# A longer directly computed key/value prologue, looser pacing of the row gathers, later edge-direction preparation, and a shortened last gather

A Trainium2 kernel in raw Bass, reviewed for correctness before it was run.

## The reference

~~~python
import numpy as np
import jax
import jax.numpy as jnp
def _softmax(x, axis=-1):
    return jax.nn.softmax(x, axis=axis)
def _gelu(x):
    return jax.nn.gelu(x, approximate=True)
def _silu(x):
    return jax.nn.silu(x)
def _sigmoid(x):
    return jax.nn.sigmoid(x)
def _layernorm(x, axis=-1, eps=1e-05):
    m = jnp.mean(x, axis=axis, keepdims=True)
    v = jnp.var(x, axis=axis, keepdims=True)
    return (x - m) / jnp.sqrt(v + eps)
def _scatter_add(tgt, idx, src, axis=0):
    return tgt.at[idx].add(src)
def _segment_sum(src, seg, n):
    return jax.ops.segment_sum(src, seg, n)
kernel_name = 'mk_gnn_resnorm_d2_gnn_r32_6c8cea'
def setup_inputs(seed: int=0):
    np.random.seed(seed)
    _w = jnp.asarray
    def _rec_inputs():
        import jax
        import jax.numpy as jnp
        _gk = jax.random.key(seed)
        x = -0.0003713 + 1 * jax.random.normal(jax.random.fold_in(_gk, 1), (3125, 128), jnp.float32)
        _s = jax.random.randint(jax.random.fold_in(_gk, 2), (50000,), 0, 3125, jnp.int32)
        _d = jax.random.randint(jax.random.fold_in(_gk, 3), (50000,), 0, 3125, jnp.int32)
        _loop = jnp.arange(3125, dtype=jnp.int32)
        src = jnp.concatenate([_s, _d, _loop])
        dst = jnp.concatenate([_d, _s, _loop])
        _o = jnp.argsort(dst, stable=True)
        src = src[_o]
        dst = dst[_o]
        edge_attr_3 = -0.000451519 + 1.00018 * jax.random.normal(jax.random.fold_in(_gk, 12), (103125, 3), jnp.float32)
        edge_weight = jax.random.uniform(jax.random.fold_in(_gk, 14), (103125,), jnp.float32, 0.0, 0.999998)
        return (x, src, dst, edge_attr_3, edge_weight)
    x, src, dst, edge_attr_3, edge_weight = _rec_inputs()
    def _L0_gnn_setup():
        import jax, jax.numpy as jnp
        import numpy as np
        N = 3125
        E = 15625
        D = 128
        H = 4
        C = 32
        HID = 512
        EPS = 1e-05
        def _layer_norm(x, w, b):
            mu = jnp.mean(x, axis=-1, keepdims=True)
            var = jnp.mean(jnp.square(x - mu), axis=-1, keepdims=True)
            return (x - mu) * jax.lax.rsqrt(var + EPS) * w + b
        def _transformer_conv(x, src, dst, Wq, bq, Wk, bk, Wv, bv, Wskip, bskip):
            q = (x @ Wq.T + bq).reshape(N, H, C)
            k = (x @ Wk.T + bk).reshape(N, H, C)
            v = (x @ Wv.T + bv).reshape(N, H, C)
            alpha = jnp.sum(q[dst] * k[src], axis=-1) / np.sqrt(C)
            m = jax.ops.segment_max(alpha, dst, num_segments=N)
            e = jnp.exp(alpha - m[dst])
            z = jax.ops.segment_sum(e, dst, num_segments=N)
            a = e / z[dst]
            msg = a[:, :, None] * v[src]
            out = jax.ops.segment_sum(msg, dst, num_segments=N)
            return out.reshape(N, H * C) + x @ Wskip.T + bskip
        key = jax.random.key(seed)
        ks = jax.random.split(key, 16)
        s = 1.0 / np.sqrt(D)
        inp = {'x': jax.random.normal(ks[0], (N, D), dtype=jnp.float32), 'edge_index': jax.random.randint(ks[1], (2, E), 0, N, dtype=jnp.int64), 'Wq': jax.random.normal(ks[2], (D, D), dtype=jnp.float32) * s, 'bq': jnp.zeros((D,), jnp.float32), 'Wk': jax.random.normal(ks[3], (D, D), dtype=jnp.float32) * s, 'bk': jnp.zeros((D,), jnp.float32), 'Wv': jax.random.normal(ks[4], (D, D), dtype=jnp.float32) * s, 'bv': jnp.zeros((D,), jnp.float32), 'Wskip': jax.random.normal(ks[5], (D, D), dtype=jnp.float32) * s, 'bskip': jnp.zeros((D,), jnp.float32), 'Wout': jax.random.normal(ks[6], (D, D), dtype=jnp.float32) * s, 'bout': jnp.zeros((D,), jnp.float32), 'ln1_w': jnp.ones((D,), jnp.float32), 'ln1_b': jnp.zeros((D,), jnp.float32), 'ln2_w': jnp.ones((D,), jnp.float32), 'ln2_b': jnp.zeros((D,), jnp.float32), 'W1': jax.random.normal(ks[7], (HID, D), dtype=jnp.float32) * s, 'b1': jnp.zeros((HID,), jnp.float32), 'W2': jax.random.normal(ks[8], (D, HID), dtype=jnp.float32) * (1.0 / np.sqrt(HID)), 'b2': jnp.zeros((D,), jnp.float32)}
        return inp
    _L0_gnn_all = _L0_gnn_setup()
    _L0_gnn_in = {k: v for k, v in _L0_gnn_all.items() if k in ('Wq', 'bq', 'Wk', 'bk', 'Wv', 'bv', 'Wskip', 'bskip', 'Wout', 'bout', 'ln1_w', 'ln1_b', 'W1', 'b1', 'W2', 'b2', 'ln2_w', 'ln2_b')}
    del _L0_gnn_all
    def _L1_gnn_setup():
        import jax, jax.numpy as jnp
        import numpy as np
        N = 50000
        E = 25000
        MUL = 32
        NB = 8
        R_MAX = 1.0
        AVG = 16.0
        SQ3 = 3.0 ** 0.5
        def _radial_embedding(r):
            x = jnp.clip(r / R_MAX, 0.0, 1.0)
            centers = jnp.arange(NB, dtype=jnp.float32) / (NB - 1)
            sigma = 1.0 / (NB - 1)
            emb = jnp.exp(-0.5 * ((x[:, None] - centers[None, :]) / sigma) ** 2)
            emb = emb * NB ** 0.5 * (r <= R_MAX).astype(jnp.float32)[:, None]
            return emb
        key = jax.random.key(seed)
        k = jax.random.split(key, 12)
        inp = {'node_feats': jax.random.normal(k[0], (N, 4 * MUL), dtype=jnp.float32), 'edge_vec': jax.random.normal(k[1], (E, 3), dtype=jnp.float32), 'edge_length': jax.random.uniform(k[2], (E,), dtype=jnp.float32), 'senders': jax.random.randint(k[3], (E,), 0, N, dtype=jnp.int32), 'receivers': jax.random.randint(k[4], (E,), 0, N, dtype=jnp.int32), 'num_nodes': N, 'W_up0': jax.random.normal(k[5], (MUL, MUL), dtype=jnp.float32), 'W_up1': jax.random.normal(k[6], (MUL, MUL), dtype=jnp.float32), 'mlp_w0': jax.random.normal(k[7], (NB, 64), dtype=jnp.float32) / NB ** 0.5, 'mlp_b0': jnp.zeros((64,), dtype=jnp.float32), 'mlp_w1': jax.random.normal(k[8], (64, 64), dtype=jnp.float32) / 8.0, 'mlp_b1': jnp.zeros((64,), dtype=jnp.float32), 'mlp_w2': jax.random.normal(k[9], (64, 4 * MUL), dtype=jnp.float32) / 8.0, 'mlp_b2': jnp.zeros((4 * MUL,), dtype=jnp.float32), 'W_out0': jax.random.normal(k[10], (2 * MUL, MUL), dtype=jnp.float32), 'W_out1': jax.random.normal(k[11], (2 * MUL, MUL), dtype=jnp.float32)}
        return inp
    _L1_gnn_all = _L1_gnn_setup()
    _L1_gnn_in = {k: v for k, v in _L1_gnn_all.items() if k in ('W_up0', 'W_up1', 'mlp_w0', 'mlp_b0', 'mlp_w1', 'mlp_b1', 'mlp_w2', 'mlp_b2', 'W_out0', 'W_out1')}
    del _L1_gnn_all
    return {'x': x, 'src': src, 'dst': dst, 'edge_attr_3': edge_attr_3, 'edge_weight': edge_weight, 'L0_gnn_Wq': _L0_gnn_in['Wq'], 'L0_gnn_bq': _L0_gnn_in['bq'], 'L0_gnn_Wk': _L0_gnn_in['Wk'], 'L0_gnn_bk': _L0_gnn_in['bk'], 'L0_gnn_Wv': _L0_gnn_in['Wv'], 'L0_gnn_bv': _L0_gnn_in['bv'], 'L0_gnn_Wskip': _L0_gnn_in['Wskip'], 'L0_gnn_bskip': _L0_gnn_in['bskip'], 'L0_gnn_Wout': _L0_gnn_in['Wout'], 'L0_gnn_bout': _L0_gnn_in['bout'], 'L0_gnn_ln1_w': _L0_gnn_in['ln1_w'], 'L0_gnn_ln1_b': _L0_gnn_in['ln1_b'], 'L0_gnn_W1': _L0_gnn_in['W1'], 'L0_gnn_b1': _L0_gnn_in['b1'], 'L0_gnn_W2': _L0_gnn_in['W2'], 'L0_gnn_b2': _L0_gnn_in['b2'], 'L0_gnn_ln2_w': _L0_gnn_in['ln2_w'], 'L0_gnn_ln2_b': _L0_gnn_in['ln2_b'], 'L1_gnn_W_up0': _L1_gnn_in['W_up0'], 'L1_gnn_W_up1': _L1_gnn_in['W_up1'], 'L1_gnn_mlp_w0': _L1_gnn_in['mlp_w0'], 'L1_gnn_mlp_b0': _L1_gnn_in['mlp_b0'], 'L1_gnn_mlp_w1': _L1_gnn_in['mlp_w1'], 'L1_gnn_mlp_b1': _L1_gnn_in['mlp_b1'], 'L1_gnn_mlp_w2': _L1_gnn_in['mlp_w2'], 'L1_gnn_mlp_b2': _L1_gnn_in['mlp_b2'], 'L1_gnn_W_out0': _L1_gnn_in['W_out0'], 'L1_gnn_W_out1': _L1_gnn_in['W_out1']}
def reference(x, src, dst, edge_attr_3, edge_weight, L0_gnn_Wq, L0_gnn_bq, L0_gnn_Wk, L0_gnn_bk, L0_gnn_Wv, L0_gnn_bv, L0_gnn_Wskip, L0_gnn_bskip, L0_gnn_Wout, L0_gnn_bout, L0_gnn_ln1_w, L0_gnn_ln1_b, L0_gnn_W1, L0_gnn_b1, L0_gnn_W2, L0_gnn_b2, L0_gnn_ln2_w, L0_gnn_ln2_b, L1_gnn_W_up0, L1_gnn_W_up1, L1_gnn_mlp_w0, L1_gnn_mlp_b0, L1_gnn_mlp_w1, L1_gnn_mlp_b1, L1_gnn_mlp_w2, L1_gnn_mlp_b2, L1_gnn_W_out0, L1_gnn_W_out1):
    import jax
    import jax.numpy as jnp
    def _L0_gnn_ref(x, Wq, bq, Wk, bk, Wv, bv, Wskip, bskip, Wout, bout, ln1_w, ln1_b, W1, b1, W2, b2, ln2_w, ln2_b, edge_index):
        import jax, jax.numpy as jnp
        import numpy as np
        N = 3125
        E = 15625
        D = 128
        H = 4
        C = 32
        HID = 512
        EPS = 1e-05
        def _layer_norm(x, w, b):
            mu = jnp.mean(x, axis=-1, keepdims=True)
            var = jnp.mean(jnp.square(x - mu), axis=-1, keepdims=True)
            return (x - mu) * jax.lax.rsqrt(var + EPS) * w + b
        def _transformer_conv(x, src, dst, Wq, bq, Wk, bk, Wv, bv, Wskip, bskip):
            q = (x @ Wq.T + bq).reshape(N, H, C)
            k = (x @ Wk.T + bk).reshape(N, H, C)
            v = (x @ Wv.T + bv).reshape(N, H, C)
            alpha = jnp.sum(q[dst] * k[src], axis=-1) / np.sqrt(C)
            m = jax.ops.segment_max(alpha, dst, num_segments=N)
            e = jnp.exp(alpha - m[dst])
            z = jax.ops.segment_sum(e, dst, num_segments=N)
            a = e / z[dst]
            msg = a[:, :, None] * v[src]
            out = jax.ops.segment_sum(msg, dst, num_segments=N)
            return out.reshape(N, H * C) + x @ Wskip.T + bskip
        src = edge_index[0]
        dst = edge_index[1]
        conv = _transformer_conv(x, src, dst, Wq, bq, Wk, bk, Wv, bv, Wskip, bskip)
        out1 = conv @ Wout.T + bout
        out2 = _layer_norm(out1 + x, ln1_w, ln1_b)
        h = jax.nn.relu(out2 @ W1.T + b1)
        out3 = h @ W2.T + b2
        out4 = _layer_norm(out3 + out2, ln2_w, ln2_b)
        return out4
    def _L1_gnn_ref(node_feats, edge_vec, edge_length, senders, receivers, num_nodes, W_up0, W_up1, mlp_w0, mlp_b0, mlp_w1, mlp_b1, mlp_w2, mlp_b2, W_out0, W_out1):
        import jax, jax.numpy as jnp
        import numpy as np
        N = 50000
        E = 25000
        MUL = 32
        NB = 8
        R_MAX = 1.0
        AVG = 16.0
        SQ3 = 3.0 ** 0.5
        def _radial_embedding(r):
            x = jnp.clip(r / R_MAX, 0.0, 1.0)
            centers = jnp.arange(NB, dtype=jnp.float32) / (NB - 1)
            sigma = 1.0 / (NB - 1)
            emb = jnp.exp(-0.5 * ((x[:, None] - centers[None, :]) / sigma) ** 2)
            emb = emb * NB ** 0.5 * (r <= R_MAX).astype(jnp.float32)[:, None]
            return emb
        f32 = jnp.float32
        rhat = edge_vec / (jnp.linalg.norm(edge_vec, axis=-1, keepdims=True) + 1e-12)
        Y1 = SQ3 * rhat
        emb = _radial_embedding(edge_length)
        h = jax.nn.silu(emb @ mlp_w0 + mlp_b0)
        h = jax.nn.silu(h @ mlp_w1 + mlp_b1)
        w = (h @ mlp_w2 + mlp_b2).reshape(-1, 4, MUL)
        s = node_feats[:, :MUL]
        v = node_feats[:, MUL:].reshape(-1, MUL, 3)
        xs = s @ W_up0 / f32(MUL) ** 0.5
        xv = jnp.einsum('nmc,mk->nkc', v, W_up1) / f32(MUL) ** 0.5
        ss = xs[senders]
        vv = xv[senders]
        m0 = w[:, 0] * ss
        m1 = w[:, 1][:, :, None] * ss[:, :, None] * Y1[:, None, :]
        m2 = w[:, 2][:, :, None] * vv
        m3 = w[:, 3] * (jnp.einsum('emc,ec->em', vv, Y1) / SQ3)
        mid_s = jnp.concatenate([m0, m3], axis=1)
        mid_v = jnp.concatenate([m1, m2], axis=1)
        msg_s = jax.ops.segment_sum(mid_s, receivers, num_segments=num_nodes)
        msg_v = jax.ops.segment_sum(mid_v, receivers, num_segments=num_nodes)
        out_s = msg_s @ W_out0 / f32(2 * MUL) ** 0.5
        out_v = jnp.einsum('nmc,mk->nkc', msg_v, W_out1) / f32(2 * MUL) ** 0.5
        out = jnp.concatenate([out_s, out_v.reshape(-1, 3 * MUL)], axis=1)
        return out / max(AVG, 1e-08)
    edge_index = jnp.stack([src, dst])
    x = _layernorm(x + _L0_gnn_ref(x, L0_gnn_Wq, L0_gnn_bq, L0_gnn_Wk, L0_gnn_bk, L0_gnn_Wv, L0_gnn_bv, L0_gnn_Wskip, L0_gnn_bskip, L0_gnn_Wout, L0_gnn_bout, L0_gnn_ln1_w, L0_gnn_ln1_b, L0_gnn_W1, L0_gnn_b1, L0_gnn_W2, L0_gnn_b2, L0_gnn_ln2_w, L0_gnn_ln2_b, edge_index), axis=-1)
    x = _layernorm(x + _L1_gnn_ref(x, edge_attr_3, edge_weight, src, dst, 3125, L1_gnn_W_up0, L1_gnn_W_up1, L1_gnn_mlp_w0, L1_gnn_mlp_b0, L1_gnn_mlp_w1, L1_gnn_mlp_b1, L1_gnn_mlp_w2, L1_gnn_mlp_b2, L1_gnn_W_out0, L1_gnn_W_out1), axis=-1)
    return x
_drawn_inputs = setup_inputs
def setup_inputs(seed=0):
    import zlib
    import numpy as np
    out = dict(_drawn_inputs(seed))
    spreads = {'L0_gnn_bq': (0.0, 0.8),
     'L0_gnn_bk': (0.0, 0.8),
     'L0_gnn_bv': (0.0, 0.1),
     'L0_gnn_bskip': (0.0, 0.1),
     'L0_gnn_bout': (0.0, 0.1),
     'L0_gnn_ln1_w': (1.0, 0.2),
     'L0_gnn_ln1_b': (0.0, 0.1),
     'L0_gnn_b1': (0.0, 0.1),
     'L0_gnn_b2': (0.0, 0.1),
     'L0_gnn_ln2_w': (1.0, 0.2),
     'L0_gnn_ln2_b': (0.0, 0.1),
     'L1_gnn_mlp_b0': (0.0, 0.531),
     'L1_gnn_mlp_b1': (0.0, 0.314),
     'L1_gnn_mlp_b2': (0.0, 0.1)}
    factors = {}
    for name, (base, spread) in spreads.items():
        noise = np.random.default_rng([zlib.crc32(name.encode()), seed]).standard_normal(out[name].shape)
        drawn = base * np.exp(spread * noise) if base else spread * noise
        out[name] = jnp.asarray(drawn.astype(out[name].dtype))
    for name, factor in factors.items():
        out[name] = (out[name] * factor).astype(out[name].dtype)
    return out
~~~

## The kernel before

This version passed the check below.

Parts that the change does not touch are left out, as marked.

~~~python
from contextlib import ExitStack
import concourse.bass as bass
from concourse import mybir
import numpy as np
P = 128
F32 = mybir.dt.float32
BF16 = mybir.dt.bfloat16
I32 = mybir.dt.int32
U32 = mybir.dt.uint32
ALU = mybir.AluOpType
ACT = mybir.ActivationFunctionType
AX = mybir.AxisListType
ET = mybir.EngineType
N, E, D, H, C, HID = 3125, 103125, 128, 4, 32, 512
EPS = 1e-5
NB = 8
QT = 4
QC = QT * P
NQ = -(-E // (P * QT))
NT = NQ * QT
BQ = 8
BT = BQ * QT
STARTS = [*range(0, 193, BQ), 197]
STOPS = STARTS[1:] + [NQ]
BATCHES = len(STARTS)
RING = 16
HOTS = 4
TURNS = 3
RELS = 4
QWINS = 6
CHAIN = 4
XQ = 4
LAG = BQ + CHAIN
NODE_TILES = -(-(N + P) // P)
NW = NODE_TILES * P
TABLE_TILES = -(-N // P)
CT = 4
CW = CT * P
CUTS = [0, 1, 5, 9, 13, 17, 21, 24, 25]
NCH = len(CUTS) - 1
GE = NT * P // 16
EC = 256
EMB_STEPS = -(-GE // EC)
REAL = -(-E // P)
HS = BT + 1
BIG = 1e38
assert NQ % 2 == 0 and H * BT == P and NT * P >= E and 4 * NT <= NW
assert all(0 < e - s <= BQ for s, e in zip(STARTS, STOPS)) and QT * (NQ - 1) < REAL
K_ID, K_IOTA, K_NEGB, K_LN, K_EPS, K_NEGP = 0, 128, 256, 257, 258, 259
K_N = 260
V_BSKIP, V_BOUT, V_L1W, V_L1B, V_L2W, V_L2B, V_B2, V_B1, V_MB0, V_MB1 = 0, 1, 2, 3, 4, 5, 6, 7, 11, 12
V_N = 13
W_SKIP, W_OUT, W_1, W_2, W_UP, W_M1, W_OA, W_OB, W_M0, W_M2 = 0, 128, 256, 768, 1280, 1408, 1536, 1664, 1792, 1920
W_N = 2176
def batch_of(q):
    return max(b for b in range(BATCHES) if STARTS[b] <= q)
def steps_at(q):
    for b in range(BATCHES):
        if 0 <= q - STOPS[b] < CHAIN:
            return b, [n for n in (2 * (q - STOPS[b]), 2 * (q - STOPS[b]) + 1) if n < 7]
    return None, []
def bank_free(b):
    return STARTS[b - 1]
def shorter(b):
    return STOPS[b] - STARTS[b] < (STOPS[b - 2] - STARTS[b - 2] if b >= 2 else BQ)
def pads_to(b):
    return sum(shorter(i) for i in range(b + 1))
def emb_step(q, at):
    i, rest = divmod(q - at, 7)
    return i if rest == 0 and 0 <= i < EMB_STEPS else None
def real_tiles(q):
    return range(min(QT, REAL - QT * q))
DOUBLES = (198, 200)
def weigh_slots():
    slots, slot = [], 0
    while len(slots) < NQ:
        for _ in range(2 if slot in DOUBLES or slot >= NQ else 1):
            j = len(slots)
            if j < NQ and slot >= STOPS[batch_of(j)] + CHAIN:
                slots.append(slot)
        slot += 1
    return slots
WEIGH_SLOTS = weigh_slots()
def weigh_slot(j):
    return WEIGH_SLOTS[j]
LAST_SLOT = weigh_slot(NQ - 1) + 3
assert all(weigh_slot(STARTS[b - 1] - 1) <= STOPS[b] for b in range(2, BATCHES))
SUMS = 4
SKIPS = [*range(4, 11)]
XROWS = [*range(36, 64, 2)]
# ... lines 91 to 94 left out
def build(nc, a, out):
    with ExitStack() as ctx:
        def sb(name, shape, dt=F32):
            return ctx.enter_context(nc.sbuf_tensor(name, shape, dt))
        def sem(name):
            return ctx.enter_context(nc.semaphore(name))
        def slot_sems(name, n):
            return [sem(f"{name}{i}") for i in range(n)]
        def dram(name, shape, dt=F32):
            return nc.dram_tensor(name, shape, dt, kind="Internal").ap()
        q_tab = dram("q_tab", [NW, D])
        kv_tab = dram("kv_tab", [TABLE_TILES * P, 2 * D])
        up_tab = dram("up_tab", [TABLE_TILES * P, D])
        r_far = dram("r_far", [NT * P])
        emb_rows = dram("emb_rows", [NB, NT * P])
        rel_far = dram("rel_far", [NT * P], BF16)
        consts = sb("consts", [P, K_N])
        vecs = sb("vecs", [P, V_N])
# ... lines 113 to 157 left out
        ps = ctx.enter_context(nc.psum_tensor("ps", [P, 8, 512], F32))
# ... lines 159 to 206 left out
        MA = hotf[:, 0:2 * QC].rearrange("p (b t f) -> p b t f", b=2, t=QT)
        MB = hotf[:, 2 * QC:4 * QC].rearrange("p (b t f) -> p b t f", b=2, t=QT)
# ... lines 209 to 215 left out
        def qrows(q):
            i = q % QWINS
            return qwin[:, i] if i < 4 else exb[:, i - 4]
        ld = {k: sem("ld_" + k) for k in ("w", "graph", "const", "src", "r", "attr", "weights", "lanes", "dense", "rows")}
        xt_mm, xt_sb, xkv_mm, xkv_sb = sem("xt_mm"), sem("xt_sb"), sem("xkv_mm"), sem("xkv_sb")
        far_in, emb_out = slot_sems("far_in", 2), slot_sems("emb_out", 2)
        ld_x = slot_sems("ld_x", 4)
        rel_ready, r_ready, r_out, emb_sq, emb_ready, pad_ready = (
            sem("rel_ready"), sem("r_ready"), sem("r_out"), sem("emb_sq"), sem("emb_ready"), sem("pad_ready"))
        rel_out, res_ready, row_sum = sem("rel_out"), sem("res_ready"), sem("row_sum")
        yprep, bprep, b2_in, const_ready, rows_ready = sem("yprep"), sem("bprep"), sem("b2_in"), sem("const_ready"), sem("rows_ready")
        kv_mm, kv_sb, kv_out, q_mm, q_sb, q_out = (
            sem("kv_mm"), sem("kv_sb"), sem("kv_out"), sem("q_mm"), sem("q_sb"), sem("q_out"))
        rows_in, q_in, rel_in = slot_sems("rows_in", RING), slot_sems("q_in", QWINS), slot_sems("rel_in", RELS)
        square_ready, hot_ready, squareT_ready, hotT_ready = sem("square_ready"), sem("hot_ready"), sem("squareT_ready"), sem("hotT_ready")
        qe_ready, prod_ready, score_ready = sem("qe_ready"), sem("prod_ready"), sem("score_ready")
# ... lines 232 to 255 left out
        pairs = [range(2 * g, min(2 * g + 2, TABLE_TILES)) for g in range(-(-TABLE_TILES // 2))]
        fours = [range(4 * g, min(4 * g + 4, NODE_TILES)) for g in range(-(-NODE_TILES // 4))]
        assert len(fours) == 7
        def chunk_tiles(j):
            return range(CUTS[j], CUTS[j + 1])
# ... lines 261 to 266 left out
        def gathers_to(q):
            return 16 * sum(len(real_tiles(i)) for i in range(q % RING, q + 1, RING))
        def tile_cols(t):
            return slice(t * P, (t + 1) * P)
# ... lines 271 to 273 left out
            return ((4, 5), (3, 6))[g % 2]
        def adds_before(j):
            return 1 + QT * j + len([s for s in STARTS[1:] if s < j])
        block = ctx.enter_context(nc.Block())
        @block.sync
        def _(sp):
            sp.dma_start(src_col[:], a["src_col"]).then_inc(ld["src"], 16)
            sp.dma_start(wqkv[:], a["wqkv"]).then_inc(ld["w"], 16)
            sp.dma_start(bqkv[:], a["bqkv"].partition_broadcast(P)).then_inc(ld["w"], 16)
            for j in range(4):
                cs = slice(j * NW // 4, (j + 1) * NW // 4)
                sp.dma_start(xT[:, cs], a["xT"][:, cs]).then_inc(ld_x[j], 16)
            sp.wait_ge(rel_ready, 1)
            sp.dma_start(rel_far.rearrange("(p n) -> p n", p=P), rel_rows).then_inc(rel_out, 16)
            for g, tiles in enumerate(fours):
                sp.wait_ge(q_sb, g + 1)
                sp.dma_start(q_tab[tiles[0] * P:(tiles[-1] + 1) * P, :].rearrange("(t p) f -> p t f", p=P),
                             q_stage[:, g, 0:len(tiles) * D].rearrange("p (t f) -> p t f", f=D)).then_inc(q_out, 16)
            sp.wait_ge(rel_out, 16)
            sp.wait_ge(q_out, 16 * len(fours))
            sp.wait_ge(ld["graph"], 32)
            def numbers(q):
                if q >= RELS:
                    sp.wait_ge(squareT_ready, q - RELS + 1)
                sp.dma_start(rel[:, q % RELS, :], rel_far[q * QC:(q + 1) * QC].partition_broadcast(P)).then_inc(rel_in[q % RELS], 16)
            def windows(q):
                if q == 4:
                    sp.wait_ge(rel_ready, 2)
                if q >= QWINS:
                    sp.wait_ge(qe_ready, q - QWINS + 1)
# ... lines 304 to 306 left out
                for k in range(QT):
                    sp.dma_start(qrows(q)[:, k, :], q_tab[bass.ds(base[k], P), :]).then_inc(q_in[q % QWINS], 16)
            def batch_rows(b):
                if b:
# ... lines 311 to 324 left out
                sp.dma_start(emb_rows.rearrange("k (g n) -> g k n", g=16)[:, :, at:at + n],
                             emb[:, i % 2, 0:n]).then_inc(emb_out[i % 2], 16)
            numbers(0)
            for q in range(NQ):
                if q + 1 < NQ:
                    numbers(q + 1)
                windows(q)
                if q == 2:
                    sp.dma_start(wskip, a["weights"][:, W_SKIP:W_SKIP + D]).then_inc(ld["w"], 16)
                    sp.dma_start(vecs[:], a["vecs"]).then_inc(ld["w"], 16)
                if q == 3:
                    batch_rows(0)
                    sp.dma_start(yvec[:], a["attr_col"]).then_inc(ld["attr"], 16)
                    sp.dma_start(b2f[0:1, 0, :], a["mlp_b2"]).then_inc(b2_in, 16)
                    sp.wait_ge(r_ready, 2)
                    sp.dma_start(r_far.rearrange("(p n) -> p n", p=P), r_col).then_inc(r_out, 16)
                if q == 5:
                    sp.wait_ge(r_out, 16)
                if emb_step(q, 6) is not None:
                    spread_lengths(emb_step(q, 6))
                if q == 14:
                    sp.dma_start(row_vecs[:].rearrange("p k f -> p (k f)"), a["row_vecs"].partition_broadcast(P)).then_inc(ld["dense"], 16)
                if q == 18:
                    sp.wait_ge(yprep, 12)
                    sp.dma_start(xc.rearrange("p t f -> p (t f)"), a["x_rows"]).then_inc(ld_x[0], 16)
                if q == 26:
                    sp.dma_start(xb[:].rearrange("p t f -> p (t f)"), a["x_rows"]).then_inc(ld_x[1], 16)
                if q == 9:
                    sp.wait_ge(bprep, 6)
                    for k in range(3):
                        sp.dma_start(b2rows[k:k + 1, :], b2p[0:1, k, :]).then_inc(b2_in, 16)
                if emb_step(q, 18) is not None:
                    store_embedding(emb_step(q, 18))
                if q + 1 in STOPS[1:-1]:
# ... lines 359 to 364 left out
            for j in range(NCH):
                sp.wait_ge(up_sb, j + 1)
                sp.dma_start(up_tab[node_cols(j), :].rearrange("(t p) f -> p t f", p=P),
                             exb[:, j % 2, 0:count(j), :]).then_inc(up_out[j % 2], 16)
            for n in range(NQ // 2):
# ... lines 370 to 379 left out
                if full:
                    sp.dma_start(out[full[0] * P:(full[-1] + 1) * P, :].rearrange("(t p) f -> p t f", p=P),
                                 last[:, full[0]:full[-1] + 1, :]).then_inc(fin_out, 16)
                for t in tiles[len(full):]:
                    sp.dma_start(out[t * P:N, :], last[0:N - t * P, t, :]).then_inc(fin_out, 16)
            sp.wait_ge(fin_out, 16 * NCH)
        @block.gpsimd
        def _(pool):
            pool.wait_ge(ld["src"], 16)
            for q in range(XQ):
                for k in range(QT):
                    t = q * QT + k
                    if k % 2 == 0 and 1 <= t // 2 <= 3:
                        pool.wait_ge(q_sb, t)
                    if k % 2 == 0 and t // 2 >= 4:
                        pool.wait_ge(kv_sb, 3 * (t // 2) - 11)
                    nc.gpsimd.indirect_dma_start(
                        xg[:, q, k, :], None, a["x_tab"],
                        bass.IndirectOffsetOnAxis(src_col[:, t:t + 1].bitcast(U32), 0)).then_inc(rows_in[q], 16)
            pool.wait_ge(kv_out, 16 * len(pairs))
            pool.wait_ge(q_out, 16 * len(fours))
            for q in range(XQ, NQ):
                if q >= RING:
                    pool.wait_ge(msg_ready, q - RING + 1)
                if q >= 6:
                    pool.wait_ge(qe_ready, q - 1)
                for k in real_tiles(q):
                    t = q * QT + k
                    summed = len([j for j in range(NQ) if weigh_slot(j) <= q - 3])
                    if k == 2 and summed:
                        pool.wait_ge(sum_ready, summed)
                    nc.gpsimd.indirect_dma_start(
                        kvr[:, q % RING, k, :], None, kv_tab,
                        bass.IndirectOffsetOnAxis(src_col[:, t:t + 1].bitcast(U32), 0)).then_inc(rows_in[q % RING], 16)
            pool.wait_ge(conv, NCH)
            pool.wait_ge(u1_sb, NCH)
            nc.gpsimd.memset(acc[:], 0.0).then_inc(acc2_zero, 1)
            for b in range(2):
                pool.wait_ge(up_out[b], 16 * len(range(b, NCH, 2)))
            for q in range(NQ):
                if q >= RING:
                    pool.wait_ge(g_used, q - RING + 1)
                if q >= 6:
                    pool.wait_ge(w_mm, q - 1)
                for k in real_tiles(q):
                    t = q * QT + k
                    if k == 2 and q >= 6:
                        pool.wait_ge(sum2_ready, QT * (q - 2))
                    nc.gpsimd.indirect_dma_start(
                        upr[:, q % RING, k, :], None, up_tab,
                        bass.IndirectOffsetOnAxis(src_col[:, t:t + 1].bitcast(U32), 0)).then_inc(rows_in[q % RING], 16)
        @block.tensor
        def _(pe):
            pe.wait_ge(ld["w"], 32)
            landed = 0
            for g, tiles in enumerate(fours):
                while landed < 4 and landed * NW // 4 < (tiles[-1] + 1) * P:
                    pe.wait_ge(ld_x[landed], 16)
                    landed += 1
                if g >= 4:
                    pe.wait_ge(q_sb, g - 3)
                for k, t in enumerate(tiles):
                    mm = pe.matmul(ps[:, 4 + g % 4, D * k:D * (k + 1)], xT[:, tile_cols(t)], wqkv[:, 0:D], start=True, stop=True)
                mm.then_inc(q_mm, 1)
            for g, tiles in enumerate(pairs):
                if g >= 4:
                    pe.wait_ge(kv_sb, g - 3)
                for k, t in enumerate(tiles):
                    mm = pe.matmul(ps[:, g % 4, 2 * D * k:2 * D * (k + 1)], xT[:, tile_cols(t)], wqkv[:, D:3 * D], start=True, stop=True)
                mm.then_inc(kv_mm, 1)
            pe.wait_ge(ld["const"], 16)
            pe.wait_ge(kv_sb, len(pairs))
            pe.wait_ge(q_sb, len(fours))
            def x_turned(g):
                pe.wait_ge(rows_in[g], 16 * QT)
                if g:
                    pe.wait_ge(xt_sb, g)
# ... lines 457 to 475 left out
            def sums(j):
                pe.wait_ge(msg_ready, j + 1)
                pe.wait_ge(hot_ready, j + 1)
                if j == SUMS - 1:
                    pe.wait_ge(skip_sb, len(fours))
                if j >= SUMS:
                    pe.wait_ge(acc_step, adds_before(j - SUMS + 1))
# ... lines 483 to 485 left out
            def skip(i):
                pe.wait_ge(ld["w"], 64)
                if i:
                    pe.wait_ge(skip_sb, i)
                cols = slice(fours[i][0] * P, (fours[i][-1] + 1) * P)
                pe.matmul(ps[:, 7, 0:len(fours[i]) * P], wskip, xT[:, cols], start=True, stop=True).then_inc(skip_mm, 1)
            def prepare():
                pe.wait_ge(ld["weights"], 16)
                pe.wait_ge(skip_sb, len(fours))
                pe.wait_ge(prod_ready, NQ)
                pe.matmul(ps[:, 1, 0:P], centring[:], wt(W_UP), start=True, stop=True).then_inc(prep_mm, 1)
            one = ident[0:1, 0:1]
            def chain(b, step):
# ... lines 499 to 506 left out
                if step in (1, 4):
                    pe.wait_ge(local_ready, 4 * b + (2 if step == 1 else 4))
                    pe.transpose(ps[0:1, bank, P:2 * P], fw[:, P - 1:P], ident)
                    pe.transpose(ps[0:1, bank, 2 * P:3 * P], bw[:, 0:1], ident).then_inc(ends_mm, 1)
                if step in (2, 5):
                    pe.wait_ge(row_ready, 4 * b + (2 if step == 2 else 4))
                    if step == 5:
                        pe.wait_ge(ratio_ready, 3 * b + 3)
# ... lines 515 to 596 left out
            for j in range(NCH + 1):
# ... lines 598 to 610 left out
                if j:
                    up(j - 1)
                if j < NCH and ks[2:]:
                    mlp(j, ks[2:])
                if j + 1 < NCH:
# ... lines 616 to 664 left out
            for j in range(NCH):
                if j == 0:
                    pe.wait_ge(acc2_step, QT * NQ + 1)
                if j >= 4:
                    pe.wait_ge(fin_sb, j - 3)
                for k, t in enumerate(chunk_tiles(j)):
                    to = ps[:, j % 4, k * P:(k + 1) * P]
                    pe.matmul(to, acc[:, 0, tile_cols(t)], wt(W_OA), start=True, stop=False)
                    mm = pe.matmul(to, acc[:, 1, tile_cols(t)], wt(W_OB), start=False, stop=True)
                mm.then_inc(fin_mm, 1)
        @block.scalar
        def _(act):
            act.dma_start(dst_rows, a["dst_rows"]).then_inc(ld["rows"], 16)
            act.dma_start(first_rows, a["first_rows"]).then_inc(ld["rows"], 16)
            act.dma_start(consts[:], a["consts"]).then_inc(ld["const"], 16)
            act.dma_start(dst_i, a["dst_col"]).then_inc(ld["graph"], 16)
            act.dma_start(base_i[:], a["dst_first"].partition_broadcast(P)).then_inc(ld["graph"], 16)
            act.dma_start(r_col, a["r_col"]).then_inc(ld["r"], 16)
            for g, tiles in enumerate(pairs):
                act.wait_ge(kv_sb, g + 1)
                act.dma_start(kv_tab[tiles[0] * P:(tiles[-1] + 1) * P, :].rearrange("(t p) f -> p t f", p=P),
                              kv_stage[:, g, 0:len(tiles) * 2 * D].rearrange("p (t f) -> p t f", f=2 * D)).then_inc(kv_out, 16)
            def x_copied(g):
                act.wait_ge(xt_mm, g + 1)
                if g >= 2:
# ... lines 690 to 697 left out
            def make_hots(q):
                if q == 0:
                    act.wait_ge(rel_ready, 2)
                    act.wait_ge(xkv_mm, XQ)
                if q >= HOTS:
                    act.wait_ge(sum_ready, q - HOTS + 1)
# ... lines 704 to 712 left out
            def skipped(i):
                act.wait_ge(skip_mm, i + 1)
                cols = slice(fours[i][0] * P, (fours[i][-1] + 1) * P)
                nc.scalar.activation(skipT[:, cols], ps[:, 7, 0:len(fours[i]) * P], ACT.Identity, bias=vec(V_BSKIP)).then_inc(skip_sb, 1)
            def prepare():
                act.wait_ge(ld["weights"], 16)
# ... lines 719 to 751 left out
            for q in range(-3, LAST_SLOT):
                b, steps = steps_at(q)
                for step in steps[:1]:
                    chain(b, step)
                for j in weighed(q + 1):
                    make_hots(j)
                for step in steps[1:]:
                    chain(b, step)
                if q + 3 < NQ:
                    turned(q + 3)
                if q + 4 < XQ:
                    x_copied(q + 4)
                if q in SKIPS:
                    skipped(SKIPS.index(q))
                if q == 6:
                    act.wait_ge(yprep, 5)
                    nc.scalar.activation(ysq0, ysq0, ACT.Sqrt).then_inc(yprep, 1)
                if q == NQ + 2:
                    prepare()
                i = emb_step(q, 10)
                if i is not None:
                    act.wait_ge(far_in[i % 2], 16 * (i // 2 + 1))
                    nc.scalar.activation(emb[:, i % 2, :], emb[:, i % 2, :], ACT.Square, bias=consts[:, K_NEGB:K_NEGB + 1],
                                         scale=float(NB - 1)).then_inc(emb_sq, 1)
                i = emb_step(q, 11)
                if i is not None:
                    act.wait_ge(emb_sq, i + 1)
                    nc.scalar.activation(emb[:, i % 2, :], emb[:, i % 2, :], ACT.Exp, bias=consts[:, K_LN:K_LN + 1],
# ... lines 780 to 867 left out
        @block.vector
        def _(dve):
            v = nc.vector
            yv = yvec[:].rearrange("p (t c) -> p t c", c=3)
            v.memset(row_bw[0:1, H * HS:H * HS + 2], -BIG).then_inc(rows_ready, 1)
            v.memset(tile_max[0:1].rearrange("p k (h t) -> p k h t", h=H)[:, :, :, 0], -BIG).then_inc(rows_ready, 1)
            v.memset(flag[:, 0:1], 0.0).then_inc(acc_step, 1)
            v.memset(ones3[:], 1.0).then_inc(const_ready, 1)
            v.memset(flag[:, 1:2], 0.0).then_inc(rows_ready, 1)
            v.memset(scr[:, P:P + 1], 0.0).then_inc(rows_ready, 1)
            v.memset(sum_bw[0:1, H * HS:H * HS + 2], 0.0).then_inc(rows_ready, 1)
            v.memset(tile_sum[0:1].rearrange("p k (h t) -> p k h t", h=H)[:, :, :, 0], 0.0).then_inc(rows_ready, 1)
            dve.wait_ge(ld["rows"], 32)
            v.tensor_tensor(rel_rows, dst_rows, first_rows, ALU.subtract).then_inc(rel_ready, 1)
            dve.wait_ge(ld["w"], 32)
            for g, tiles in enumerate(fours):
                n = len(tiles)
                dve.wait_ge(q_mm, g + 1)
                v.tensor_tensor(q_stage[:, g, 0:n * D].rearrange("p (t f) -> p t f", t=n),
                                ps[:, 4 + g % 4, 0:n * D].rearrange("p (t f) -> p t f", t=n),
                                bqkv[:, 0:D].unsqueeze(1).to_broadcast([P, n, D]), ALU.add).then_inc(q_sb, 1)
            for g, tiles in enumerate(pairs):
                n = len(tiles)
                dve.wait_ge(kv_mm, g + 1)
                v.tensor_tensor(kv_stage[:, g, 0:n * 2 * D].rearrange("p (t f) -> p t f", t=n),
                                ps[:, g % 4, 0:n * 2 * D].rearrange("p (t f) -> p t f", t=n),
                                bqkv[:, D:3 * D].unsqueeze(1).to_broadcast([P, n, 2 * D]), ALU.add).then_inc(kv_sb, 1)
            def x_biased(g):
                dve.wait_ge(xkv_mm, g + 1)
                for i in range(2):
                    v.tensor_tensor(kvr[:, g, 2 * i:2 * i + 2, :], ps[:, x_banks(g)[i], :].rearrange("p (t f) -> p t f", t=2),
                                    bqkv[:, D:3 * D].unsqueeze(1).to_broadcast([P, 2, 2 * D]), ALU.add).then_inc(xkv_sb, 1)
            dve.wait_ge(ld["graph"], 32)
            v.tensor_tensor(nrel[:], base_i[:], dst_i, ALU.subtract).then_inc(rel_ready, 1)
            x_biased(0)
            dve.wait_ge(ld["const"], 16)
            v.tensor_scalar(centring[:], ident, 1.0 / D, 1.0 / np.sqrt(32).item(), ALU.subtract, ALU.mult).then_inc(const_ready, 1)
            dve.wait_ge(ld["r"], 16)
            v.tensor_scalar(r_over, r_col, 1.0, 1e4, ALU.is_gt, ALU.mult).then_inc(r_ready, 1)
            dve.wait_ge(r_ready, 1)
            v.scalar_tensor_tensor(out=r_col, in0=r_col, scalar=0.0, in1=r_over, op0=ALU.max, op1=ALU.add).then_inc(r_ready, 1)
            def square_norms():
                dve.wait_ge(ld["attr"], 16)
                v.tensor_tensor(ysq0, yv[:, :, 0], yv[:, :, 0], ALU.mult).then_inc(yprep, 1)
                v.tensor_tensor(ysq1, yv[:, :, 1], yv[:, :, 1], ALU.mult).then_inc(yprep, 1)
                dve.wait_ge(yprep, 2)
                v.tensor_tensor(ysq0, ysq0, ysq1, ALU.add).then_inc(yprep, 1)
                dve.wait_ge(yprep, 3)
                v.tensor_tensor(ysq1, yv[:, :, 2], yv[:, :, 2], ALU.mult).then_inc(yprep, 1)
                dve.wait_ge(yprep, 4)
                v.tensor_tensor(ysq0, ysq0, ysq1, ALU.add).then_inc(yprep, 1)
            def directions(part):
                ts = slice(part * NT // 2, (part + 1) * NT // 2)
                dve.wait_ge(yprep, 6)
                if part:
                    dve.wait_ge(yprep, 9)
                v.tensor_scalar(ysq0[:, ts], ysq0[:, ts], 1e-12, None, ALU.add).then_inc(yprep, 1)
                dve.wait_ge(yprep, 3 * part + 7)
                v.reciprocal(ysq1[:, ts], ysq0[:, ts]).then_inc(yprep, 1)
                dve.wait_ge(yprep, 3 * part + 8)
                v.scalar_tensor_tensor(out=yv[:, ts, :], in0=yv[:, ts, :], scalar=np.sqrt(3).item(),
                                       in1=ysq1[:, ts].unsqueeze(2).to_broadcast([P, NT // 2, 3]), op0=ALU.mult, op1=ALU.mult).then_inc(yprep, 1)
            def biased_rows(i):
                to, row = (xc, row_bout) if i < len(fours) else (xb, row_l2b)
                ts = slice(fours[i % len(fours)][0], min(fours[i % len(fours)][-1] + 1, TABLE_TILES))
                dve.wait_ge(ld["dense"], 16)
                dve.wait_ge(ld_x[i // len(fours)], 32)
                v.tensor_tensor(to[:, ts, :], to[:, ts, :], row.unsqueeze(1).to_broadcast([P, ts.stop - ts.start, D]), ALU.add).then_inc(xb_ready, 1)
            def bias_pieces():
                dve.wait_ge(b2_in, 16)
                v.tensor_scalar(b2f[0:1, 0, 96:128], b2f[0:1, 0, 96:128], 1.0 / np.sqrt(3).item(), None, ALU.mult).then_inc(bprep, 1)
                for k in range(3):
                    dve.wait_ge(bprep, 2 * k + 1)
                    v.tensor_copy(b2p[0:1, k, :], b2f[0:1, k, :]).then_inc(bprep, 1)
                    if k < 2:
                        dve.wait_ge(bprep, 2 * k + 2)
                        v.tensor_tensor(b2f[0:1, k + 1, :], b2f[0:1, k, :], b2p[0:1, k, :], ALU.subtract).then_inc(bprep, 1)
            def bases(q):
                _, base = nc.values_load_multi_w_load_instructions(
# ... lines 947 to 949 left out
            def product(q):
                dve.wait_ge(qe_ready, q + 1)
                if q < XQ:
                    dve.wait_ge(xkv_sb, 2 * (q + 1))
                else:
                    dve.wait_ge(rows_in[q % RING], gathers_to(q))
                if q >= 2:
                    dve.wait_ge(score_ready, q - 1)
                v.tensor_tensor(work[:, q % 2, :].rearrange("p (t f) -> p t f", t=QT),
                                ps[:, 1 + q % 2, :].rearrange("p (t f) -> p t f", t=QT), kvr[:, q % RING, :, 0:D], ALU.mult).then_inc(prod_ready, 1)
            def scores(q):
                b = batch_of(q)
# ... lines 962 to 977 left out
            def shrink_first(j, base):
# ... lines 979 to 981 left out
                to = acc[:, 1, bass.ds(base[0], 1)]
                v.tensor_scalar(to, to, sum_states[:, b % 2, 2:3], None, ALU.mult).then_inc(acc_step, 1)
            def add_tile(j, k, base):
                if k == 0:
# ... lines 986 to 989 left out
            def chain(b, step):
# ... lines 991 to 993 left out
                if step == 0:
# ... lines 995 to 1001 left out
                    dve.wait_ge(mask_ready, 4 * b + 1)
                    v.tensor_scalar(masks[:], same[:], 0.5, 2 * BIG, ALU.subtract, ALU.mult).then_inc(mask_ready, 1)
                    dve.wait_ge(mask_ready, 4 * b + 2)
                    v.tensor_scalar(row_masks[0:1], row_same[0:1], 0.5, 2 * BIG, ALU.subtract, ALU.mult).then_inc(mask_ready, 1)
                    dve.wait_ge(mask_ready, 4 * b + 3)
                    dve.wait_ge(scr_mm, b + 1)
                    v.tensor_tensor_scan(fw[:], masks[:, 0:P], turned_scores, -BIG, ALU.min, ALU.max).then_inc(local_ready, 1)
                    v.tensor_tensor_scan(bw[:, ::-1], following, turned_scores[:, ::-1], -BIG, ALU.min, ALU.max).then_inc(local_ready, 1)
                if step == 1:
# ... lines 1011 to 1018 left out
                    v.tensor_tensor(grown[0:1, 0, :], row_bw[0:1, 0:H * HS].rearrange("p (h t) -> p h t", h=H)[:, :, 1],
                                    tile_max[0:1, 0, :].rearrange("p (h t) -> p h t", h=H)[:, :, 0], ALU.subtract).then_inc(grown_ready, 1)
                    dve.wait_ge(grown_ready, 2 * b + 1)
                    v.tensor_scalar(grown[0:1, 1, :], grown[0:1, 0, :], 0.0, None, ALU.max).then_inc(grown_ready, 1)
                if step == 2:
                    dve.wait_ge(back_sb, 2 * b + 1)
# ... lines 1025 to 1028 left out
                    if b:
                        dve.wait_ge(probs_mm, b)
                    v.tensor_tensor(scr[:, 0:P], turned_scores, bw[:], ALU.subtract).then_inc(shift_ready, 1)
                if step == 3:
                    dve.wait_ge(less_ready, b + 1)
# ... lines 1034 to 1068 left out
            for q in range(LAST_SLOT):
                b, steps = steps_at(q)
                if q in STARTS and shorter(batch_of(q)):
                    pad_lanes(batch_of(q))
                adding, weighing = added(q), weighed(q)
                for n in range(max(len(adding), len(weighing), 1)):
                    j = adding[n] if n < len(adding) else None
                    if n < len(weighing):
                        weigh(weighing[n])
                    if j is not None:
                        base = bases(j)
                        if j in STARTS[1:]:
                            shrink_first(j, base)
                        add_tile(j, 0, base)
                    if n == 0 and q < NQ:
                        product(q)
                    if n == 0 and q + 1 < XQ:
                        x_biased(q + 1)
                    if n == 0:
                        for step in steps[:1]:
                            chain(b, step)
                    if j is not None:
                        add_tile(j, 1, base)
                        add_tile(j, 2, base)
                    if n == 0 and q < NQ:
                        scores(q)
                    if j is not None:
                        add_tile(j, 3, base)
                for step in steps[1:]:
                    chain(b, step)
                if q == 9:
                    v.memset(acc[:, 1, :], 0.0).then_inc(acc_zero, 1)
                if q == 4:
                    bias_pieces()
                if q == 5:
                    square_norms()
                if q in (7, 8):
                    directions(q - 7)
                if q == 34:
                    dve.wait_ge(ld["dense"], 16)
                    v.tensor_tensor(row_b2, row_b2, row_l1b, ALU.add).then_inc(row_sum, 1)
                if q in XROWS:
                    biased_rows(XROWS.index(q))
                if q == 10:
                    dve.wait_ge(b2_in, 64)
                    v.tensor_copy(b2rep[0:3], b2rows[0:3].unsqueeze(1).to_broadcast([3, QT, D])).then_inc(const_ready, 1)
                if q == 11:
                    dve.wait_ge(yprep, 12)
                    dve.wait_ge(r_out, 16)
                    dve.wait_ge(acc_zero, 1)
            dve.wait_ge(acc_step, adds_before(NQ))
            dve.wait_ge(ld["dense"], 16)
            dve.wait_ge(skip_sb, len(fours))
            def wide(row, j):
                return row.unsqueeze(1).to_broadcast([P, count(j), D])
            def bank(b, j):
                return ps[:, b, 0:width(j)].rearrange("p (t f) -> p t f", f=D)
            def attended(j):
                if j >= 2:
                    dve.wait_ge(out1_mm, j - 1)
                v.tensor_tensor(convs[:, j % 2, 0:width(j)], acc[:, 1, node_cols(j)], skipT[:, node_cols(j)], ALU.add).then_inc(conv, 1)
            rounds = [0]
            def moments_of(n, g, j, src):
# ... lines 1132 to 1165 left out
            def centre(j):
# ... lines 1167 to 1169 left out
                for k in range(count(j)):
                    op = v.scalar_tensor_tensor(out=u2[:, k, :], in0=u2[:, k, :], scalar=moments[:, 1, j % 2, k, 0:1], in1=row_l2w,
                                                op0=ALU.subtract, op1=ALU.mult)
                op.then_inc(za_ready, 1)
            def third_input(j):
                inverse_root(1, j, j)
                dve.wait_ge(inv[1], j + 1)
                dve.wait_ge(za_ready, j + 1)
                dve.wait_ge(xb_ready, 2 * len(fours))
                dve.wait_ge(conv, j + 1)
                for k, t in enumerate(chunk_tiles(j)):
# ... lines 1181 to 1196 left out
            attended(1)
            dve.wait_ge(xb_ready, len(fours))
            first_sum(0)
            inverse_root(0, 0, 0)
# ... lines 1201 to 1235 left out
            for q in range(NQ):
# ... lines 1237 to 1245 left out
                vyb = vy[:, b].rearrange("p t (c m) -> p t c m", c=3)
                dve.wait_ge(rows_in[q % RING], gathers_to(NQ - 1 - (NQ - 1 - q % RING) % RING) + gathers_to(q))
                v.tensor_tensor(vyb, vv, y, ALU.mult).then_inc(vy_ready, 1)
                dve.wait_ge(w_mm, q + 1)
# ... lines 1250 to 1295 left out
_SHAPES = {
# ... lines 1297 to 1383 left out
def kernel(**inputs):
# ... lines 1385 to 1389 left out
    for k, shape in _SHAPES.items():
        assert arrays[k].shape == shape, (k, arrays[k].shape, shape)
        aps[k] = nc.dram_tensor("in_" + k, shape, mybir.dt.from_np(arrays[k].dtype), kind="ExternalInput").ap()
    out = nc.dram_tensor("out_rows", (N, D), F32, kind="ExternalOutput").ap()
# ... lines 1394 to 1397 left out
~~~

## The change

The change shortens the start of the kernel. Six edge groups instead of four take their key/value rows from gathered `x` rows multiplied on the fly, so they need not wait for the key/value table, and the gathers up to group 11 may run ahead without pacing. Loads and vector work not needed early (the relative-row subtraction, the edge vectors and their normalisation) move later, leaving the first transfers and slots to the critical path. The last edge tile gathers only its real rows.

~~~diff
--- before.py
+++ after.py
@@ -28,9 +28,10 @@
 TURNS = 3
 RELS = 4
 QWINS = 6
 CHAIN = 4
-XQ = 4
+XQ = 6
+FREE = 12
 LAG = BQ + CHAIN
 NODE_TILES = -(-(N + P) // P)
 NW = NODE_TILES * P
 TABLE_TILES = -(-N // P)
@@ -42,8 +43,9 @@
 EC = 256
 EMB_STEPS = -(-GE // EC)
 REAL = -(-E // P)
 HS = BT + 1
+LAST_ROWS = E - (REAL - 1) * P
 BIG = 1e38
 assert NQ % 2 == 0 and H * BT == P and NT * P >= E and 4 * NT <= NW
 assert all(0 < e - s <= BQ for s, e in zip(STARTS, STOPS)) and QT * (NQ - 1) < REAL
 K_ID, K_IOTA, K_NEGB, K_LN, K_EPS, K_NEGP = 0, 128, 256, 257, 258, 259
@@ -282,11 +284,12 @@
             sp.dma_start(bqkv[:], a["bqkv"].partition_broadcast(P)).then_inc(ld["w"], 16)
             for j in range(4):
                 cs = slice(j * NW // 4, (j + 1) * NW // 4)
                 sp.dma_start(xT[:, cs], a["xT"][:, cs]).then_inc(ld_x[j], 16)
-            sp.wait_ge(rel_ready, 1)
-            sp.dma_start(rel_far.rearrange("(p n) -> p n", p=P), rel_rows).then_inc(rel_out, 16)
             for g, tiles in enumerate(fours):
+                if g == 5:
+                    sp.wait_ge(rel_ready, 1)
+                    sp.dma_start(rel_far.rearrange("(p n) -> p n", p=P), rel_rows).then_inc(rel_out, 16)
                 sp.wait_ge(q_sb, g + 1)
                 sp.dma_start(q_tab[tiles[0] * P:(tiles[-1] + 1) * P, :].rearrange("(t p) f -> p t f", p=P),
                              q_stage[:, g, 0:len(tiles) * D].rearrange("p (t f) -> p t f", f=D)).then_inc(q_out, 16)
             sp.wait_ge(rel_out, 16)
@@ -333,14 +336,15 @@
                     sp.dma_start(wskip, a["weights"][:, W_SKIP:W_SKIP + D]).then_inc(ld["w"], 16)
                     sp.dma_start(vecs[:], a["vecs"]).then_inc(ld["w"], 16)
                 if q == 3:
                     batch_rows(0)
-                    sp.dma_start(yvec[:], a["attr_col"]).then_inc(ld["attr"], 16)
                     sp.dma_start(b2f[0:1, 0, :], a["mlp_b2"]).then_inc(b2_in, 16)
                     sp.wait_ge(r_ready, 2)
                     sp.dma_start(r_far.rearrange("(p n) -> p n", p=P), r_col).then_inc(r_out, 16)
                 if q == 5:
                     sp.wait_ge(r_out, 16)
+                if q == 8:
+                    sp.dma_start(yvec[:], a["attr_col"]).then_inc(ld["attr"], 16)
                 if emb_step(q, 6) is not None:
                     spread_lengths(emb_step(q, 6))
                 if q == 14:
                     sp.dma_start(row_vecs[:].rearrange("p k f -> p (k f)"), a["row_vecs"].partition_broadcast(P)).then_inc(ld["dense"], 16)
@@ -388,30 +392,27 @@
             pool.wait_ge(ld["src"], 16)
             for q in range(XQ):
                 for k in range(QT):
                     t = q * QT + k
-                    if k % 2 == 0 and 1 <= t // 2 <= 3:
-                        pool.wait_ge(q_sb, t)
-                    if k % 2 == 0 and t // 2 >= 4:
-                        pool.wait_ge(kv_sb, 3 * (t // 2) - 11)
                     nc.gpsimd.indirect_dma_start(
                         xg[:, q, k, :], None, a["x_tab"],
                         bass.IndirectOffsetOnAxis(src_col[:, t:t + 1].bitcast(U32), 0)).then_inc(rows_in[q], 16)
             pool.wait_ge(kv_out, 16 * len(pairs))
             pool.wait_ge(q_out, 16 * len(fours))
             for q in range(XQ, NQ):
                 if q >= RING:
                     pool.wait_ge(msg_ready, q - RING + 1)
-                if q >= 6:
+                if q >= FREE:
                     pool.wait_ge(qe_ready, q - 1)
                 for k in real_tiles(q):
                     t = q * QT + k
                     summed = len([j for j in range(NQ) if weigh_slot(j) <= q - 3])
                     if k == 2 and summed:
                         pool.wait_ge(sum_ready, summed)
+                    n = P if t < REAL - 1 else LAST_ROWS
                     nc.gpsimd.indirect_dma_start(
-                        kvr[:, q % RING, k, :], None, kv_tab,
-                        bass.IndirectOffsetOnAxis(src_col[:, t:t + 1].bitcast(U32), 0)).then_inc(rows_in[q % RING], 16)
+                        kvr[0:n, q % RING, k, :], None, kv_tab,
+                        bass.IndirectOffsetOnAxis(src_col[0:n, t:t + 1].bitcast(U32), 0)).then_inc(rows_in[q % RING], 16)
             pool.wait_ge(conv, NCH)
             pool.wait_ge(u1_sb, NCH)
             nc.gpsimd.memset(acc[:], 0.0).then_inc(acc2_zero, 1)
             for b in range(2):
@@ -424,11 +425,12 @@
                 for k in real_tiles(q):
                     t = q * QT + k
                     if k == 2 and q >= 6:
                         pool.wait_ge(sum2_ready, QT * (q - 2))
+                    n = P if t < REAL - 1 else LAST_ROWS
                     nc.gpsimd.indirect_dma_start(
-                        upr[:, q % RING, k, :], None, up_tab,
-                        bass.IndirectOffsetOnAxis(src_col[:, t:t + 1].bitcast(U32), 0)).then_inc(rows_in[q % RING], 16)
+                        upr[0:n, q % RING, k, :], None, up_tab,
+                        bass.IndirectOffsetOnAxis(src_col[0:n, t:t + 1].bitcast(U32), 0)).then_inc(rows_in[q % RING], 16)
         @block.tensor
         def _(pe):
             pe.wait_ge(ld["w"], 32)
             landed = 0
@@ -673,8 +675,9 @@
                     mm = pe.matmul(to, acc[:, 1, tile_cols(t)], wt(W_OB), start=False, stop=True)
                 mm.then_inc(fin_mm, 1)
         @block.scalar
         def _(act):
+            act.wait_ge(ld_x[1], 16)
             act.dma_start(dst_rows, a["dst_rows"]).then_inc(ld["rows"], 16)
             act.dma_start(first_rows, a["first_rows"]).then_inc(ld["rows"], 16)
             act.dma_start(consts[:], a["consts"]).then_inc(ld["const"], 16)
             act.dma_start(dst_i, a["dst_col"]).then_inc(ld["graph"], 16)
@@ -762,9 +765,9 @@
                 if q + 4 < XQ:
                     x_copied(q + 4)
                 if q in SKIPS:
                     skipped(SKIPS.index(q))
-                if q == 6:
+                if q == 12:
                     act.wait_ge(yprep, 5)
                     nc.scalar.activation(ysq0, ysq0, ACT.Sqrt).then_inc(yprep, 1)
                 if q == NQ + 2:
                     prepare()
@@ -876,25 +879,28 @@
             v.memset(flag[:, 1:2], 0.0).then_inc(rows_ready, 1)
             v.memset(scr[:, P:P + 1], 0.0).then_inc(rows_ready, 1)
             v.memset(sum_bw[0:1, H * HS:H * HS + 2], 0.0).then_inc(rows_ready, 1)
             v.memset(tile_sum[0:1].rearrange("p k (h t) -> p k h t", h=H)[:, :, :, 0], 0.0).then_inc(rows_ready, 1)
-            dve.wait_ge(ld["rows"], 32)
-            v.tensor_tensor(rel_rows, dst_rows, first_rows, ALU.subtract).then_inc(rel_ready, 1)
             dve.wait_ge(ld["w"], 32)
             for g, tiles in enumerate(fours):
                 n = len(tiles)
                 dve.wait_ge(q_mm, g + 1)
                 v.tensor_tensor(q_stage[:, g, 0:n * D].rearrange("p (t f) -> p t f", t=n),
                                 ps[:, 4 + g % 4, 0:n * D].rearrange("p (t f) -> p t f", t=n),
                                 bqkv[:, 0:D].unsqueeze(1).to_broadcast([P, n, D]), ALU.add).then_inc(q_sb, 1)
+                if g == 4:
+                    dve.wait_ge(ld["rows"], 32)
+                    v.tensor_tensor(rel_rows, dst_rows, first_rows, ALU.subtract).then_inc(rel_ready, 1)
             for g, tiles in enumerate(pairs):
                 n = len(tiles)
                 dve.wait_ge(kv_mm, g + 1)
                 v.tensor_tensor(kv_stage[:, g, 0:n * 2 * D].rearrange("p (t f) -> p t f", t=n),
                                 ps[:, g % 4, 0:n * 2 * D].rearrange("p (t f) -> p t f", t=n),
                                 bqkv[:, D:3 * D].unsqueeze(1).to_broadcast([P, n, 2 * D]), ALU.add).then_inc(kv_sb, 1)
             def x_biased(g):
                 dve.wait_ge(xkv_mm, g + 1)
+                if g == 4:
+                    dve.wait_ge(q_out, 16 * len(fours))
                 for i in range(2):
                     v.tensor_tensor(kvr[:, g, 2 * i:2 * i + 2, :], ps[:, x_banks(g)[i], :].rearrange("p (t f) -> p t f", t=2),
                                     bqkv[:, D:3 * D].unsqueeze(1).to_broadcast([P, 2, 2 * D]), ALU.add).then_inc(xkv_sb, 1)
             dve.wait_ge(ld["graph"], 32)
@@ -1099,12 +1105,12 @@
                 if q == 9:
                     v.memset(acc[:, 1, :], 0.0).then_inc(acc_zero, 1)
                 if q == 4:
                     bias_pieces()
-                if q == 5:
+                if q == 11:
                     square_norms()
-                if q in (7, 8):
-                    directions(q - 7)
+                if q in (13, 14):
+                    directions(q - 13)
                 if q == 34:
                     dve.wait_ge(ld["dense"], 16)
                     v.tensor_tensor(row_b2, row_b2, row_l1b, ALU.add).then_inc(row_sum, 1)
                 if q in XROWS:
@@ -1112,11 +1118,12 @@
                 if q == 10:
                     dve.wait_ge(b2_in, 64)
                     v.tensor_copy(b2rep[0:3], b2rows[0:3].unsqueeze(1).to_broadcast([3, QT, D])).then_inc(const_ready, 1)
                 if q == 11:
-                    dve.wait_ge(yprep, 12)
                     dve.wait_ge(r_out, 16)
                     dve.wait_ge(acc_zero, 1)
+                if q == 16:
+                    dve.wait_ge(yprep, 12)
             dve.wait_ge(acc_step, adds_before(NQ))
             dve.wait_ge(ld["dense"], 16)
             dve.wait_ge(skip_sb, len(fours))
             def wide(row, j):
~~~

## The check

The check is the build for the chip, then a run in the instruction-level simulator with its race detector on. The run must end, and the outputs must be finite and agree with the reference within bounds. The ways it can end:

A. it passes
B. a data race: two accesses to the same memory (SBUF, PSUM or DRAM) that nothing orders, a PSUM bank conflict among them
C. a semaphore race: a wait that different increments can meet, or an increment or clear that is not ordered with a wait and can change what the wait sees
D. deadlock or hang: instructions wait on each other for ever, whether the build finds the cycle, the simulator stops, or the run times out
E. NaN or inf turns up in an output or on the way
F. wrong values: finite, but they differ from the reference by more than the check allows
G. a read of memory that was never written or still holds another tile's data, or an access out of bounds
H. the build refuses the kernel: no space, an operand or instruction that the hardware rules do not allow, or a check of the builder such as low-precision accumulation
I. the chip stops the program with an error

## The review, before the run

Sizes: NQ = 202, NT = 808, REAL = 806, LAST_ROWS = 103125 − 805·128 = 85.

**Ring slots 4 and 5.** These are now written by `x_biased(4)` and `x_biased(5)` on the vector engine. Formerly the pool gathers wrote them after `kv_out` and `q_out`. The new `dve.wait_ge(q_out, 16 * len(fours))` at g == 4 covers a staging area for q there, and g == 5 follows in program order. There is no wait on `kv_out`, so the kv staging must lie elsewhere; that declaration is not shown. The wait cannot deadlock: the q stores on SP need only `q_sb` and `rel_ready` 1, both produced before the main loop.

**Slots 6 to 11.** These lose the `qe_ready` wait and keep only `kv_out` and `q_out`. No ring reuse occurs before q = 16. The hazard would be another early view in those slots, such as `xg` or the row-number temporaries. From slot 12, `qe_ready` ≥ 11 still orders the gather behind the prologue transposes. The old `q_sb`/`kv_sb` waits on the x gathers look like pacing, since tiles 0 and 1 had none.

**Prologue counts.** `rows_in[4]` and `rows_in[5]` get 4·16 = 64, which is what `x_turned` waits for. `gathers_to(20)` is 128, so later counts hold. The q = 20 gather waits `msg_ready` 5, after the first use. `product(4)` waits `xkv_sb` 10, reached at the end of q = 3. `x_copied(4)` and `x_copied(5)` fall at scalar q = 0 and 1. `turned(3)` and `turned(4)` before them need only early qe products. `make_hots(0)` waits `xkv_mm` 6 at q = 11, long afterwards. The banks (4,5)/(3,6) are last read at DVE q = 4; the score chain starts at 8 and the sums at 12. Skip products start in bank 7 at q = 4, and `x_kv` should already have waited for the copies. The PE loop is hidden, but the visible engines scale with XQ.

**Edge directions.** The sequence is load at SP q = 8, squares at DVE 11, root at ACT 12, directions at 13 and 14, and the self-wait at 16. Each DVE/ACT distance is unchanged. ACT at q = 12 needs `turned(15)`, which depends on qe near 12 and so on products near 10. It therefore does not wait on the DVE tail of 13. SP at q = 18 still waits `yprep` 12 before loading `xc`; by then windows to 18 and numbers to 19 are issued, enough for DVE to finish 14. The work now overlaps weighing and adding. `xc` is loaded behind `yprep` while adds write `acc[:, 1]`, so the square buffers appear to be outside the zeroed half. The memset at q = 9 then does no harm.

**Relative rows.** `rel_rows` is computed after q group 4, and SP waits `rel_ready` 1 before storing group 5. ACT loads its inputs after `ld_x[1]` ≥ 16, which SP issues unconditionally. There is no cycle. The second increment of `ld_x[1]` comes at SP q = 26, far behind that wait.

**Short gather.** Tile 805 is q = 201, k = 1, slot 9. Rows 85 to 127 keep finite data from q = 185. Tiles 806 and 807 were never gathered and already used stale slot contents, so padding lanes tolerate this. The same holds for `upr` in the second pass. The DMA page of the Trainium skill says a full completion still delivers 16 whatever the shape, so the counts stand.

**Numerics.** No arithmetic on real edges changes in dtype or structure.

Least trust: the hidden views, namely where the enlarged `xg` lies and what shares slots 4 to 11. The added `q_out` wait and the FREE bound suggest that the layout was considered.

A 62%, B 15%, C 2%, D 8%, E 1%, F 4%, G 3%, H 4%, I 1%.

Forecast: A

## The result

The version passed the check. It also gave the right result on a Trainium2 chip.

## Which parts matter

Each of these was run through the same check:

- the change without its part at lines 286 to 343 (from `sp.wait_ge(rel_ready, 1)`) of the kernel before: passed the check
- the change without its part at lines 392 to 413 (from `if k % 2 == 0 and 1 <= t // 2 <= 3:`) of the kernel before: deadlocked ("DeadlockException: Deadlock detected! / simulate(): machine quiescent with 5 timeline(s) still parked — deadlock: /   core 0 I-13204: parked on SemWait { wait: SyncWait { sync_type: semaphore, id: 146, ant_name: Some("rows_in4"), wait_mode: sem_ge_imm, wait_value: Some(64), wait_reg: None }, receive_overhead_ns: 12 }")
- the change without its part at lines 766 to 889 (from `if q == 6:`) of the kernel before: deadlocked ("DeadlockException: Deadlock detected! / simulate(): machine quiescent with 14 timeline(s) still parked — deadlock: /   core 0 I-13277: parked on DeviceAcquire { device: Engine { engine: PE, component: WAIT_STAGE }, role: OTHER, parts: DeviceParts { mask: 65535, mode: 0 } }")

## Why

**Longer prologue and its gathers.** With `XQ = 6` the pool issues x gathers for t = 0 to 23. The deleted line `pool.wait_ge(kv_sb, 3 * (t // 2) - 11)` could be met with `XQ = 4`. There t // 2 reached 7 and the largest value was 10. `kv_sb` rises once per pair, and 25 table tiles make 13 pairs.

At t = 16 the old wait asks for 13, which is met. At t = 18 (group 4, k = 2) it asks for 16, which can never come. Two gathers of group 4 have then been issued, so `rows_in[4]` stops at 32. The tensor engine's `pe.wait_ge(rows_in[g], 16 * QT)` needs 64.

The run without the part at lines 392 to 413 ended this way, parked on `rows_in4` with wait value 64. Deleting these waits, or giving them new thresholds, is therefore required by the new `XQ`. That run stops before slots 6 to 11 are gathered, so it says nothing about `FREE`.

**Edge-direction preparation.** The vector engine now forms the squares at the end of slot 11 (`yprep` reaches 5). The scalar engine takes the root at slot 12 (`yprep` 6), and `directions` runs at 13 and 14 (`yprep` 12). Each consumer comes after its producer in slot order.

The run without the part at lines 766 to 889 leaves the root at scalar slot 6, behind `turned(9)`, waiting for `yprep` 5. The holder is `square_norms()` at the end of vector slot 11, behind `product(11)`, which waits `qe_ready` 12. The scalar engine issues `turned(10)` and `turned(11)` only at its slots 7 and 8. If those feed `qe_ready`, as the names suggest (the bodies are left out), each engine waits for the other. That run did deadlock.

Leaving the part out also puts `rel_rows` back before the q groups. That move looks harmless, since its inputs are loaded without waiting on the vector engine. It was not run alone.

Two later waits fit the shift. `dve.wait_ge(yprep, 12)` moved from slot 11 to 16. Left at 11, the vector engine would wait for increments it makes itself at 13 and 14 (not run). SP's own `yprep` 12 wait at q = 18 stands after windows up to 18 are issued, and `product(14)` waits for `qe_ready` 15, the count for window 14.

**Moves on SP.** The run without the part at lines 286 to 343 passed, so correctness does not need the later `rel_far` store or the later `yvec` load. With the store first, SP waits for `rel_ready` 1, raised after vector q group 4. That group needs `q_mm`, and `q_stage[:, g]` has a place per group, so nothing there waits for SP's stores.

**Ring counts.** Slots 4 and 5 receive four increments of 16 from x gathers, exactly what four table gathers gave. `gathers_to` and the second pass's sum of both passes therefore stay right.

**Slots 4 to 11.** `x_biased(4)` waits for `q_out`, and `x_biased(5)` follows on the same engine. Gathers for slots 6 to 11 follow the `kv_out` and `q_out` waits. The passing race check shows no unordered access in this run. Whether the new `q_out` wait is needed was not run. SP already waits for `q_out` before its first window load, which may order it anyway.

**Short last gather.** `LAST_ROWS` is 103125 − 805·128 = 85. Tile 805 is group 201, slot 9, k = 1. Rows 85 to 127 hold group 185's rows, already landed and finite. Their harmlessness rests on padding handling that is left out; the correct output supports it.

## On a chip

The version also gave the right result on a Trainium2 chip, so the main question a simulator pass leaves open is answered for that run. The 85-row gathers still count fully: the Trainium skill's DMA page says a gpsimd-issued transfer posts all 16 increments whatever its shape. Nothing shown covers repeated chip runs with other timing.

## The review in hindsight

The forecast was right. The deciding steps were the increment counts for slots 4 and 5 and the slot-by-slot placing of the edge preparation: squares at 11, root at 12, directions at 13 and 14, self-wait at 16. The deadlock of the run without the part at lines 766 to 889 fits that ordering argument.

One step was right as far as it went but incomplete: "The old `q_sb`/`kv_sb` waits on the x gathers look like pacing, since tiles 0 and 1 had none." The review judged their deletion from the missing early waits and never put the new range into `3 * (t // 2) - 11`. At t = 18 that gives 16 against a final `kv_sb` of 13. The deletion, or new thresholds, was needed for the kernel to finish at all, and the arithmetic was available from the printed lines.

## What to carry to other kernels

When a loop bound grows, evaluate every semaphore threshold computed from the loop index at its new last trip and compare it with the producer's final count. A wait that only paced the old loop can become one that never ends. When a producer stage moves to a later slot, check every consumer on the other engines, move those that would now come before it, and check waits an engine makes on its own increments too.
